# A change to a kernel

A Trainium2 kernel in raw Bass. Each change is traced through the code before it is run; then its result is given, and at the end why.

## The inputs

From the reference program:

~~~python
kernel_name = 'mk_gps_d2_gnn_r16_e1eab3'
~~~

The reference program's inputs, by name, type and shape:

~~~text
x: float32 [3125, 256]
src: int32 [50000]
dst: int32 [50000]
edge_weight: float32 [50000]
L0_gnn_W1: float32 [256, 256]
L0_gnn_b1: float32 [256]
L0_gnn_W2: float32 [256, 256]
L0_gnn_b2: float32 [256]
L0_mix_w_qkv: float32 [768, 256, 5]
L0_mix_bn_gamma: float32 [768]
L0_mix_bn_beta: float32 [768]
L0_mix_w_dw: float32 [768, 1, 5]
L0_mix_w_pw: float32 [768, 32, 1]
L0_mix_w_res: float32 [256, 512, 1]
L0_mix_b_res: float32 [256]
L0_ffn_Wr: float32 [256, 8]
L0_ffn_br: float32 [8]
L0_ffn_W1: float32 [8, 256, 512]
L0_ffn_b1: float32 [8, 512]
L0_ffn_W2: float32 [8, 512, 256]
L0_ffn_b2: float32 [8, 256]
L0_ffn_gamma: float32 [256]
L0_ffn_beta: float32 [256]
L1_gnn_W1: float32 [256, 1024]
L1_gnn_b1: float32 [1024]
L1_gnn_W2: float32 [1024, 256]
L1_gnn_b2: float32 [256]
L1_mix_kln_weight: float32 [8, 1, 32]
L1_mix_kln_bias: float32 [8, 1, 32]
L1_mix_vln_weight: float32 [8, 1, 32]
L1_mix_vln_bias: float32 [8, 1, 32]
L1_ffn_gate_w: float32 [256, 16]
L1_ffn_gate_b: float32 [16]
L1_ffn_w1: float32 [16, 256, 512]
L1_ffn_b1: float32 [16, 512]
L1_ffn_w2: float32 [16, 512, 256]
L1_ffn_b2: float32 [16, 256]
L1_ffn_gamma: float32 [256]
L1_ffn_beta: float32 [256]
~~~

## The kernel

This version passes the check below. Parts that the changes do not touch are left out, as marked.

~~~python
import math
from contextlib import ExitStack
import numpy as np
import concourse.bass as bass
from concourse import mybir
F32 = mybir.dt.float32
I32 = mybir.dt.int32
U32 = mybir.dt.uint32
BF16 = mybir.dt.bfloat16
ALU = mybir.AluOpType
ACT = mybir.ActivationFunctionType
AX = mybir.AxisListType
ds = bass.ds
P = 128
N = 3125
D = 256
KD = D // P
E = 50000
U = 5
T = -(-N // P)
NP = T * P
NI = T // U
TAIL = N - (T - 1) * P
assert T % U == 0
C = 4
GE = C * P
B = 4
G = -(-E // (GE * B)) * B
GB = G // B
W = 80
MAXR = -(-N // W)
NA = NP + P
BIG = 16384.0
LN = ("l0", "f0", "l1", "f1")
COPIES = ("l0", "f0", "f1")
COPIED = 2
CH = U * P
HALF = CH // 2
NCH = NP // CH
TD = 3 * D
KQ = TD // P
# ... lines 42 to 44 left out
TOPK = 2
TILES1 = (TOPK * N + E1 * (P - 1)) // P
PAIRS = -(-TILES1 // 2)
SLOTS = 2 * PAIRS * P
HC = 32
HEADS = D // HC
CAPACITY = float(math.ceil(N * 1.25 / E0))
MAXNORM = float(np.float32(1.0 - 1e-5))
ATANH_MAX = math.atanh(MAXNORM)
TINY = 1e-30
class Asked:
    def __init__(self, engine, asked, answered):
        self.engine, self.asked, self.answered, self.n = engine, asked, answered, 0
    def ask(self, instruction):
        self.n += 1
        instruction.then_inc(self.asked, 1)
        self.engine.wait_ge(self.answered, self.n)
    def take(self):
        self.n += 1
        self.engine.wait_ge(self.asked, self.n)
    def give(self, instruction):
        instruction.then_inc(self.answered, 1)
class Chain:
    def __init__(self, engine, semaphore):
        self.engine, self.semaphore = engine, semaphore
        self.before, self.n, self.base = 0, 0, None
    def __call__(self, instruction):
        instruction.then_inc(self.semaphore, 1)
        self.n += 1
        at = self.before + self.n
        self.engine.wait_ge(self.semaphore, at if self.base is None else self.base + at)
    def enter(self, i, per):
        self.before, self.n, self.per, self.base = self.before + self.n, 0, per, i * per
    def leave(self, times):
        assert self.n == self.per, (self.n, self.per)
        self.before, self.n, self.base = self.before + self.per * times, 0, None
def kernel_body(nc, A, out):
    with ExitStack() as ctx:
        def sb(name, shape, dt=F32):
            return ctx.enter_context(nc.sbuf_tensor(name, shape, dt))
        semaphores = {}
        def S(name):
            if name not in semaphores:
                semaphores[name] = ctx.enter_context(nc.semaphore(name))
            return semaphores[name]
        X = sb("X", [P, T, D])
        big = sb("big", [P, KD * NP + (KD + 1) * NA])
        XNT = big[:, 0:KD * NP].rearrange("p (k n) -> p k n", k=KD)
        ACC = big[:, KD * NP:KD * NP + (KD + 1) * NA].rearrange("p (k n) -> p k n", k=KD + 1)
        MB = sb("MB", [P, T, D])
        ident = sb("ident", [P, P])
        iota = sb("iota", [P, W])
        ones = sb("ones", [P, P])
# ... lines 98 to 100 left out
        before = sb("before", [P, P])
        pcol = sb("pcol", [P, 2])
        tables = sb("tables", [P, 4, (G + 1) * C])
        def table(k):
            return tables[:, k, :].rearrange("p (g c) -> p g c", c=C)
# ... lines 106 to 125 left out
        NWORK = 20640
        work = sb("work", [P, NWORK])
        PS = ctx.enter_context(nc.psum_tensor("PS", [P, 8, 512], F32))
        xn_dram = nc.dram_tensor("xn_table", (NP, D), F32).ap()
        xe_dram = nc.dram_tensor("expert_rows", (SLOTS + TOPK * P, D), F32).ap()
        xs_dram = nc.dram_tensor("xs_table", (NP, D), F32).ap()
        def areas(*sizes, start=0):
            at, found = start, []
            for n in sizes:
                found.append(work[:, at:at + n])
                at += n
            assert at <= NWORK, at
            return found
        def v3(ap, b):
            return ap.rearrange("p (a b) -> p a b", b=b)
# ... lines 141 to 144 left out
        GATHER = B * C * D + 3 * C * W
        xb = v3(gflat[:, 0:U * D], D)
        hb = v3(gflat[:, U * D:2 * U * D], D)
        mflat = MB[:, :, :].rearrange("p t d -> p (t d)")
# ... lines 149 to 166 left out
        Y = v3(areas(T * D, start=GATHER)[0], D)
# ... lines 168 to 170 left out
        f0w1_, f0w2_, f0h_, f0b1_, f0row_, gb0_, f0r_ = areas(
            TOPK * KD * F0, TOPK * 4 * D, TOPK * 4 * CH, TOPK * 4, 3 * D, 2 * D, 200, start=GATHER)
        f0w1 = f0w1_.rearrange("p (e k f) -> p e k f", e=TOPK, k=KD)
        f0w2 = f0w2_.rearrange("p (e k f) -> p e k f", e=TOPK, k=4)
# ... lines 175 to 179 left out
        wexp = f0r_[:, 122:124]
        g1w1_, g1w2_, g1h_, g1b1_, g1row_, kvp_, vwb_, kwc_, z_, = areas(
            KD * HID1, 8 * D, 8 * CH, 8, D, 4 * D, 2 * D, 8, 4 * D, start=GATHER)
# ... lines 183 to 185 left out
        kv = v3(kvp_[:, 0:D], P)
        kt1, kt2 = v3(kvp_[:, D:2 * D], P), v3(kvp_[:, 2 * D:3 * D], P)
        vwb, vbb = v3(vwb_[:, 0:D], P), v3(vwb_[:, D:2 * D], P)
        stg1 = gflat[:, 0:U * D].rearrange("p (u k n) -> p u k n", u=U, k=KD)
# ... lines 190 to 200 left out
        NTILE = 2 * PAIRS
# ... lines 202 to 220 left out
        def stage_end(eng, k):
            eng.drain().then_inc(S("stages"), 1)
            eng.wait_ge(S("stages"), 5 * k)
        def col(ap, t):
            return ap[:, ds(t, 1)]
        def tile_of(ap, t):
            return ap[:, ds(t, 1), :].rearrange("p a b -> p (a b)")
        def row(ap):
            return ap.rearrange("(a n) -> a n", a=1)
        full_groups, last_group = E // GE, E % GE
        def tiles_stats(src, i):
            nc.vector.sem_inc(S("dve_seen"), 1)
            for u in range(U):
                ins = nc.vector.bn_stats(tile_of(st, i * U + u), tile_of(src, i * U + u))
            return ins
        def ln_stats(v, ch, root, eps):
            for t in range(T):
                ins = nc.vector.bn_aggr(mv[:, t, :], st[:, t, :])
            ch(ins)
            root.ask(nc.vector.tensor_scalar(rs[:, :], mv[:, :, 1], eps, None, ALU.add))
            ch(nc.vector.reciprocal(rs[:, :], rs[:, :]))
            ch(nc.vector.scalar_tensor_tensor(out=nm[:, :], in0=mv[:, :, 0], scalar=-1.0, in1=rs[:, :],
                                              op0=ALU.mult, op1=ALU.mult))
        def root_of(fn, ap, scale=1.0):
            fn.take()
            fn.give(nc.scalar.activation(ap, ap, ACT.Sqrt, scale=scale))
        def ln_tiles_dve(v, s, scaled=None, extra=None):
            with v.Fori(0, NI) as i:
                for u in range(U):
                    t = i * U + u
                    v.wait_ge(S("ln_tp"), LN.index(s) * (T + U) + t + 1)
                    if s != "l1" and u < COPIED:
                        v.wait_ge(S("ln_mb"), COPIES.index(s) * (NI + 1) * COPIED + i * COPIED + u + 1)
                    nc.vector.tensor_scalar(xb[:, u, :], tile_of(X, t), col(rs, t), col(nm, t),
                                            ALU.mult, ALU.add).then_inc(S("ln_xb"), 1)
# ... lines 256 to 261 left out
        def ln_tiles_pe(pe, s, scaled=False, after=None):
            if s == "f0":
                nc.tensor.matmul(PS[:, 7, 0:KD], zeros[:, :], ident[:, 0:KD], start=True, stop=False, skip_group_check=True)
            nc.tensor.sem_inc(S("ln_tp"), U)
            with pe.Fori(0, NI) as i:
                for u in range(U):
                    t = i * U + u
                    pe.wait_ge(S("ln_xb"), LN.index(s) * T + t + 1)
                    pe.wait_ge(S("ln_free"), LN.index(s) * (T + U) + t + 1)
                    for k in range(KD):
                        ins = nc.tensor.transpose(PS[:, u, k * P:(k + 1) * P], xb[:, u, k * P:(k + 1) * P], ident[:, :])
                    if s == "f0":
                        for m in range(KD):
                            ins = nc.tensor.matmul(PS[:, 7, m:m + 1], xb[:, u, m * P:(m + 1) * P], ones[:, 0:1],
                                                   start=False, stop=False, skip_group_check=True)
                    if scaled:
                        pe.wait_ge(S(s + "_hb"), t + 1)
                        for k in range(KD):
                            ins = nc.tensor.transpose(PS[:, u, D + k * P:D + (k + 1) * P],
                                                      hb[:, u, k * P:(k + 1) * P], ident[:, :])
                        for m in range(KD):
                            nc.tensor.matmul(PS[:, 5 + m, 0:D], hb[:, u, m * P:(m + 1) * P], hb[:, u, :],
                                             start=False, stop=False, skip_group_check=True)
                            ins = nc.tensor.matmul(PS[:, 7, m:m + 1], hb[:, u, m * P:(m + 1) * P], ones[:, 0:1],
                                                   start=False, stop=False, skip_group_check=True)
                    ins.then_inc(S("ln_tp"), 1)
                if after is not None:
                    for u in range(U):
                        after(i, u, i * U + u)
        def ln_tiles_pool(pool, s):
            nc.gpsimd.sem_inc(S("ln_mb"), COPIED)
            with pool.Fori(0, NI) as i:
                for u in range(COPIED):
                    pool.wait_ge(S("ln_xb"), LN.index(s) * T + i * U + u + 1)
                    pool.sem_inc(S("idxs_seen"), 1)
                    nc.gpsimd.tensor_copy(tile_of(MB, i * U + u), xb[:, u, :]).then_inc(S("ln_mb"), 1)
        def ln_tiles_act(act, s, scaled=False):
            nc.scalar.sem_inc(S("ln_free"), U)
            act.wait_ge(S("norms"), ("l0", "f0", "l1", "f1").index(s) + 1)
            by, plus = (sc[:, 0, :], sc[:, 1, :]) if s == "l1" else (rs, nm)
            with act.Fori(0, NI) as i:
                for u in range(0 if s == "l1" else COPIED, U):
                    t = i * U + u
                    nc.scalar.activation(tile_of(MB, t), tile_of(X, t), ACT.Identity, bias=col(plus, t),
                                         scale=col(by, t)).then_inc(S("ln_mb_act"), 1)
                for u in range(U):
                    t = i * U + u
# ... lines 309 to 313 left out
        def table_store(sp, s, dram):
            with sp.Fori(0, NI) as i:
                if s == "l1":
                    sp.wait_ge(S("ln_mb_act"), 2 * NI * (U - COPIED) + i * U + U)
                else:
                    sp.wait_ge(S("ln_mb_act"), (i + 1) * (U - COPIED))
                    sp.wait_ge(S("ln_mb"), COPIES.index(s) * (NI + 1) * COPIED + i * COPIED + 2 * COPIED)
                sp.dma_start(dram.rearrange("(t p) d -> p t d", p=P)[:, ds(i * U, U), :],
                             MB[:, ds(i * U, U), :]).then_inc(S(s + "_table"), 16)
            sp.wait_ge(S(s + "_table"), 16 * NI)
        def gather_pool(pool, s, dram, r, b):
            for q in range(B):
                n = r * G + b * B + q
                nxt = (q + 1) % B
                pool.wait_ge(S(f"{s}_rows{nxt}"), (r * GB + b + (q + 1) // B) * (16 * C))
                nc.gpsimd.tensor_copy(idxs[:, nxt, :], tile_of(idx, b * B + q + 1)).then_inc(S(s + "_idxs"), 1)
                pool.wait_ge(S(s + "_sum"), n + 1)
                pool.wait_ge(S(s + "_idxs"), n + r + 1)
                nc.gpsimd.sem_inc(S("idxs_seen"), 1)
                for j in range(C):
                    nc.gpsimd.indirect_dma_start(
                        out=gath[:, q, j, :], out_offset=None, in_=dram,
                        in_offset=bass.IndirectOffsetOnAxis(ap=idxs[:, q, j:j + 1], axis=0),
                    ).then_inc(S(f"{s}_rows{q}"), 16)
        def first_indices(pool, s, r):
            if not isinstance(r, int):
                pool.wait_ge(S(s + "_idxs"), r * (G + 1))
                pool.sem_inc(S("idxs_seen"), 1)
            nc.gpsimd.tensor_copy(idxs[:, 0, :], tile_of(idx, 0)).then_inc(S(s + "_idxs"), 1)
        def gather_pe(pe, s, r, b, q, degrees):
            n = r * G + b * B + q
            h = q % 2
            pe.wait_ge(S(s + "_oh"), r * (G + 1) + b * B + q + 1)
            pe.wait_ge(S(f"{s}_rows{q}"), (r * GB + b + 1) * (16 * C))
            pe.wait_ge(S(s + "_added"), n + 1)
            for k in range(KD):
                for j in range(C):
                    ins = nc.tensor.matmul(PS[:, 5 + h, k * W:(k + 1) * W], gath[:, q, j, k * P:(k + 1) * P],
                                           oh[:, h, j, :], start=j == 0, stop=j == C - 1)
            if degrees:
                for j in range(C):
                    ins = nc.tensor.matmul(PS[:, 5 + h, KD * W:(KD + 1) * W], ones16[:, :], oh16[:, h, j, :],
                                           start=j == 0, stop=j == C - 1)
            ins.then_inc(S(s + "_sum"), 1)
        def windows(s, g, h, weighted):
            for j in range(C):
                at = rel[:, ds(g, 1), j:j + 1].rearrange("p a c -> p (a c)")
                wt_j = ewt[:, ds(g, 1), j:j + 1].rearrange("p a c -> p (a c)")
                if weighted:
                    nc.vector.tensor_scalar(oh16[:, h, j, :], iota[:, :], at, None, ALU.is_equal)
                    ins = nc.vector.tensor_scalar(oh[:, h, j, :], iota[:, :], at, wt_j, ALU.is_equal, ALU.mult)
                else:
                    ins = nc.vector.tensor_scalar(oh[:, h, j, :], iota[:, :], at, None, ALU.is_equal)
            ins.then_inc(S(s + "_oh"), 1)
        def gather_dve(v, s, r, b, q, weighted, step=None):
            g = b * B + q
            planes = KD + 1 if weighted else KD
            windows(s, g + 1, (q + 1) % 2, weighted)
            if step:
                step(b, q)
            v.wait_ge(S(s + "_sum"), r * G + g + 1 + B)
            start = v.value_load(base[0:1, ds(g, 1)], min_val=0, max_val=N)
            into = ACC[:, 0:planes, ds(start, W)]
            nc.vector.tensor_tensor(into, into, v3(PS[:, 5 + q % 2, 0:planes * W], W), ALU.add)\
                .then_inc(S(s + "_added"), 1)
            v.wait_ge(S(s + "_added"), r * G + g + 1 + 2)
        def next_round(v, s, r):
            nc.vector.tensor_scalar(rel[:, 0:G, :], rel[:, 0:G, :], -float(W), None, ALU.add)\
                .then_inc(S(s + "_round"), 1)
            nc.vector.tensor_scalar(base[:, :], base[:, :], float(W), float(N), ALU.add, ALU.min)\
                .then_inc(S(s + "_round"), 1)
            v.wait_ge(S(s + "_round"), r * 2 + 2)
        def gather_pool_all(pool, s, dram):
            first_indices(pool, s, 0)
            with pool.Fori(0, GB) as b:
                gather_pool(pool, s, dram, 0, b)
            more = pool.value_load(rounds[0:1, 0:1], min_val=1, max_val=MAXR)
            with pool.If(more > 1):
                with pool.Fori(1, more) as r:
                    first_indices(pool, s, r)
                    with pool.Fori(0, GB) as b:
                        gather_pool(pool, s, dram, r, b)
        def gather_pe_all(pe, s, degrees, step):
            nc.tensor.sem_inc(S(s + "_sum"), B)
            with pe.Fori(0, GB) as b:
                for q in range(B):
                    gather_pe(pe, s, 0, b, q, degrees)
                    step(b, q)
            more = pe.value_load(rounds[0:1, 0:1], min_val=1, max_val=MAXR)
            with pe.If(more > 1):
                with pe.Fori(1, more) as r:
                    with pe.Fori(0, GB) as b:
                        for q in range(B):
                            gather_pe(pe, s, r, b, q, degrees)
        def gather_dve_all(v, s, weighted, step):
            nc.vector.sem_inc(S(s + "_added"), 2)
            windows(s, 0, 0, weighted)
            with v.Fori(0, GB) as b:
                for q in range(B):
                    gather_dve(v, s, 0, b, q, weighted, step)
            next_round(v, s, 0)
            more = v.value_load(rounds[0:1, 0:1], min_val=1, max_val=MAXR)
            with v.If(more > 1):
                with v.Fori(1, more) as r:
                    windows(s, 0, 0, weighted)
                    with v.Fori(0, GB) as b:
                        for q in range(B):
                            gather_dve(v, s, r, b, q, weighted)
                    next_round(v, s, r)
        def slot(u):
            return PS[:, u % 4, 0:D]
        def slot_free(t, u):
            return t + 1 + {0: 4, 4: 1}.get(u, 0)
        def bank(u):
            return PS[:, u, 0:D]
        def up_pe(pe, s, c, weights, rhs, at0, units):
            for m, w in enumerate(weights):
                for h in range(2):
                    n = m * 2 + h
                    pe.wait_ge(S(s + "_upfree"), at0 + n + 1)
                    for k in range(KD):
                        ins = nc.tensor.matmul(PS[:, 4 + n % 4, 0:HALF], w[k], rhs(k, c * CH + h * HALF),
                                               start=k == 0, stop=k == KD - 1)
                    ins.then_inc(S(s + "_up"), 1)
        def up_act(act, s, c, units, at0, func, bias, into):
            for m in range(units // 2):
                for h in range(2):
                    n = m * 2 + h
                    act.wait_ge(S(s + "_up"), at0 + n + 1)
                    nc.scalar.activation(into(m)[:, h * HALF:(h + 1) * HALF], PS[:, 4 + n % 4, 0:HALF], func,
                                         bias=bias(m)).then_inc(S(s + "_upfree"), 1)
        def root_act(act, base, i):
            act.wait_ge(S("ln_var"), base + i + 1)
            nc.scalar.activation(rs5[:, :], rs5[:, :], ACT.Sqrt).then_inc(S("ln_root"), 1)
        def epilogue_act(act, base, i):
            root_act(act, base, i)
            act.wait_ge(S("ln_scale"), base + i + 1)
            act.sem_inc(S("act_seen"), 1)
            for u in range(U):
                ins = nc.scalar.activation(tile_of(MB, i * U + u), tile_of(MB, i * U + u), ACT.Identity,
                                           bias=nm5[:, u:u + 1], scale=rs5[:, u:u + 1])
            ins.then_inc(S("mbn"), 1)
        def epilogue_dve(v, ch, base, i, gb, last):
            v.sem_inc(S("dve_seen"), 1)
            for u in range(U):
                ins = nc.vector.bn_stats(st5[:, u, :], tile_of(MB, i * U + u))
            ch(ins)
            v.sem_inc(S("dve_seen"), 1)
            for u in range(U):
                ins = nc.vector.bn_aggr(mv5[:, u, :], st5[:, u, :])
            ch(ins)
            nc.vector.tensor_scalar(rs5[:, :], mv5[:, :, 1], 1e-5, None, ALU.add).then_inc(S("ln_var"), 1)
            v.wait_ge(S("ln_root"), base + i + 1)
            ch(nc.vector.reciprocal(rs5[:, :], rs5[:, :]))
            nc.vector.scalar_tensor_tensor(out=nm5[:, :], in0=mv5[:, :, 0], scalar=-1.0, in1=rs5[:, :],
                                           op0=ALU.mult, op1=ALU.mult).then_inc(S("ln_scale"), 1)
            v.wait_ge(S("mbn"), base + i + 1)
            mb = MB[:, ds(i * U, U), :]
            xx = X[:, ds(i * U, U), :]
            ch(nc.vector.tensor_tensor(mb, mb, gb[:, 0:1, :].to_broadcast((P, U, D)), ALU.mult))
            if last:
                ch(nc.vector.tensor_tensor(mb, mb, gb[:, 1:2, :].to_broadcast((P, U, D)), ALU.add))
            ch(nc.vector.tensor_tensor(xx, xx, mb, ALU.add))
            if last:
                v.sem_inc(S("x_final"), 1)
            else:
                ch(tiles_stats(X, i))
        EPILOGUE = 6
        @block.sync
        def _(sp):
            def load(dst, src, name):
                sp.dma_start(dst, src).then_inc(S(name), 16)
# ... lines 486 to 524 left out
            for h in range(KD):
                sp.dma_start(xe_dram.rearrange("(t p) d -> p t d", p=P)[:, :, h * P:(h + 1) * P],
                             zeros[:, :].rearrange("p (t d) -> p t d", t=1)
                             .to_broadcast((P, SLOTS // P + TOPK, P))).then_inc(S("slots_zero"), 16)
            stage_end(sp, 5)
            table_store(sp, "l1", xs_dram)
            stage_end(sp, 6)
            load(g1w1, A["g1_w1"].rearrange("(k p) o -> p k o", p=P), "w_g1")
            load(g1w2, A["g1_w2"].rearrange("(k p) o -> p k o", p=P), "w_g1")
            load(g1b1_, A["g1_b1"], "w_g1")
            load(g1row_[0:1, :], row(A["g1_b2"]), "w_g1")
            load(kwc_[:, 0:2], A["m1_kw"], "w_m1")
            load(kwc_[:, 2:4], A["m1_kb"], "w_m1")
            load(vwb_[:, 0:D], A["m1_vw"].partition_broadcast(P), "w_m1")
            load(vwb_[:, D:2 * D], A["m1_vb"].partition_broadcast(P), "w_m1")
            stage_end(sp, 7)
            stage_end(sp, 8)
            load(gate, A["f1_wg"].rearrange("(k p) e -> p k e", p=P), "w_gate")
            load(grow_[0:1, :], row(A["f1_bg"]), "w_gate")
            load(b2f[0:E1, :], A["f1_b2"], "w_gate")
            f1_w1, f1_w2 = (A[k].rearrange("e (k p) f -> p e k f", p=P) for k in ("f1_w1", "f1_w2"))
# ... lines 546 to 559 left out
            with sp.Fori(0, NI - 1) as i:
                sp.wait_ge(S("x_final"), i + 1)
                sp.dma_start(out[0:(T - U) * P, :].rearrange("(t p) d -> p t d", p=P)[:, ds(i * U, U), :],
                             X[:, ds(i * U, U), :]).then_inc(S("out"), 16)
            sp.wait_ge(S("x_final"), NI)
            sp.dma_start(out[(T - U) * P:(T - 1) * P, :].rearrange("(t p) d -> p t d", p=P),
                         X[:, T - U:T - 1, :]).then_inc(S("out"), 16)
            sp.dma_start(out[(T - 1) * P:N, :], X[0:TAIL, T - 1, :]).then_inc(S("out"), 16)
            sp.wait_ge(S("out"), 16 * (NI + 1))
        @block.gpsimd
        def _(pool):
# ... lines 571 to 586 left out
            pool.wait_ge(S("consts"), 6)
            nc.gpsimd.memset(ones[:, :], 1.0).then_inc(S("consts"), 1)
            nc.gpsimd.memset(zeros[:, :], 0.0).then_inc(S("consts"), 1)
            nc.gpsimd.memset(ones16[:, :], 1.0).then_inc(S("consts"), 1)
# ... lines 591 to 600 left out
            nc.gpsimd.memset(idx[:, G, :], 0).then_inc(S("consts"), 1)
            nc.gpsimd.memset(ACC[:, :, :], 0.0).then_inc(S("consts"), 1)
            nc.gpsimd.memset(H0T[:, :, NP:NP + P], 0.0).then_inc(S("consts"), 1)
            stage_end(pool, 1)
            ln_tiles_pool(pool, "l0")
            stage_end(pool, 2)
            gather_pool_all(pool, "g0", xn_dram)
            stage_end(pool, 3)
            stage_end(pool, 4)
            ln_tiles_pool(pool, "f0")
            nc.gpsimd.memset(ACC[:, 0:KD, :], 0.0)
            pool.wait_ge(S("w_f0n"), 32)
            pool.wait_ge(S("ln_mb_act"), 2 * NI * (U - COPIED))
            pool.wait_ge(S("ln_xb"), 2 * T)
            with pool.Fori(0, NI) as i:
                xx = X[:, ds(i * U, U), :]
                nc.gpsimd.tensor_tensor(xx, xx, gb0[:, 1:2, :].to_broadcast((P, U, D)), ALU.add)\
                    .then_inc(S("x_beta"), 1)
            stage_end(pool, 5)
            stage_end(pool, 6)
            gather_pool_all(pool, "g1", xs_dram)
            stage_end(pool, 7)
            stage_end(pool, 8)
            ln_tiles_pool(pool, "f1")
            stage_end(pool, 9)
            pool.wait_ge(S("f1_slots"), 1)
            pool.wait_ge(S("slots_zero"), 16 * KD)
            for t in range(T):
                if t >= U:
                    pool.wait_ge(S(f"f1_rows{t % U}"), t // U * 16 * TOPK)
                for k in range(TOPK):
                    nc.gpsimd.indirect_dma_start(
                        out=xe_dram, out_offset=bass.IndirectOffsetOnAxis(ap=slots[:, k, t:t + 1], axis=0),
                        in_=MB[:, t, :], in_offset=None).then_inc(S(f"f1_rows{t % U}"), 16)
            for u in range(U):
                pool.wait_ge(S(f"f1_rows{u}"), NI * 16 * TOPK)
            nc.gpsimd.sem_inc(S("f1_scattered"), 1)
            nc.gpsimd.sem_inc(S("f1_ys_free"), 2)
# ... lines 639 to 663 left out
        def _(act):
# ... lines 665 to 676 left out
            def mixer_relu(t):
                act.wait_ge(S("mix_conv"), t + 1)
                act.wait_ge(S("mix_hh"), t + 1)
                for j in range(KQ):
                    nc.scalar.activation(hh[:, 2 + j, :], PS[:, j // 4, (j % 4) * P:(j % 4 + 1) * P], ACT.Relu,
                                         bias=bnt[:, j:j + 1], scale=bns[:, j:j + 1]).then_inc(S("mix_h"), 1)
                act.wait_ge(S("mix_h"), t * KQ + KQ)
                nc.scalar.activation(hsq, hh[:, 2:8, :], ACT.Square)
# ... lines 685 to 739 left out
            def f0_up(c):
                act.wait_ge(S("f0_dn"), c * U + U)
                for e in range(TOPK):
                    up_act(act, "f0", c, 8, c * 16 + 8 * e, ACT.Gelu,
                           lambda m: f0b1_[:, 4 * e + m:4 * e + m + 1], lambda m: f0h[:, e, m, :])
# ... lines 745 to 754 left out
            for c in range(-(-T // 4)):
                act.wait_ge(S("dinv_mm"), c + 1)
                n = min(4 * P, NP - c * 4 * P)
                nc.scalar.activation(ACC[:, KD, c * 4 * P:c * 4 * P + n], PS[:, 3 + c % 2, 0:n], ACT.Copy)\
                    .then_inc(S("dinv_row"), 1)
            with act.Fori(0, T) as t:
                act.wait_ge(S("m1_c"), t + 1)
# ... lines 762 to 766 left out
            nc.scalar.sem_inc(S("g1_upfree"), 4)
            act.wait_ge(S("w_g1"), 16 * 4)
            with act.Fori(0, NCH) as c:
                act.wait_ge(S("g1_dn"), c * U + U)
# ... lines 771 to 778 left out
            def copy_xt(n, k):
                act.wait_ge(S("f1_tx"), n + 1 + 2)
                nc.scalar.activation(xt[:, k, :, :], v3(PS[:, k, 0:D], P), ACT.Copy).then_inc(S("f1_xt"), 1)
# ... lines 782 to 797 left out
        def _(pe):
# ... lines 799 to 837 left out
            def mixer_conv(t):
                for j in range(KQ):
                    for k in range(KD):
                        ins = nc.tensor.matmul(PS[:, j // 4, (j % 4) * P:(j % 4 + 1) * P],
                                               wc[:, k, j * P:(j + 1) * P], H0T[:, k, ds(t * P, P)],
                                               start=k == 0, stop=k == KD - 1)
                ins.then_inc(S("mix_conv"), 1)
            def mixer_pe(t, q):
# ... lines 846 to 864 left out
                elif q == 3:
# ... lines 866 to 871 left out
                    pe.wait_ge(S("mix_osq"), t + 1)
                    for j in range(4):
                        ins = nc.tensor.matmul(PS[:, 7, 0:1], osq[:, j, :], ones[:, 0:1], start=j == 0, stop=j == 3)
                    ins.then_inc(S("mix_ft"), 1)
            mixer_conv(0)
            nc.tensor.sem_inc(S("mix_ft"), 1)
            gather_pe_all(pe, "g0", True, mixer_pe)
            stage_end(pe, 3)
            nc.tensor.sem_inc(S("n0_mm"), U)
            pe.wait_ge(S("w_g0"), 16 * 4)
            pe.wait_ge(S("n0_brow"), 1)
            with pe.Fori(0, NI) as i:
                for u in range(U):
                    t = i * U + u
# ... lines 886 to 896 left out
            nc.tensor.matmul(PS[:, 7, 0:KD], zeros[:, :], ident[:, 0:KD], start=False, stop=True,
                             skip_group_check=True).then_inc(S("route_mm"), 1)
            pe.wait_ge(S("f0_ysum"), 1)
            pe.wait_ge(S("w_router"), 32)
            for k in range(KD):
                ins = nc.tensor.matmul(PS[0:1, 5, 0:E0], ysum[:, k:k + 1], wr[:, k, :], start=k == 0, stop=k == KD - 1)
            ins.then_inc(S("route_mm"), 1)
            pe.wait_ge(S("routed"), 1)
            nc.tensor.matmul(PS[:, 3, 0:TOPK], ones[0:1, :], r0[0:1, 8, 0:TOPK], start=True, stop=True)\
                .then_inc(S("route_mm"), 1)
            nc.tensor.sem_inc(S("f0_dn"), U)
            pe.wait_ge(S("w_f0"), 16 * 8)
            with pe.Fori(0, NCH) as c:
                for e in range(TOPK):
                    up_pe(pe, "f0", c, [[f0w1[:, e, k, m * P:(m + 1) * P] for k in range(KD)] for m in range(4)],
                          lambda k, at: XNT[:, k, ds(at, HALF)], c * 16 + 8 * e, 8)
                pe.wait_ge(S("f0_upfree"), c * 16 + 16 + 4)
                pe.wait_ge(S("f0_w2s"), 1)
                for u in range(U):
                    pe.wait_ge(S("f0_dfree"), slot_free(c * U + u, u))
                    nc.tensor.matmul(slot(u), ones[0:1, :], f0row_[0:1, 2 * D:3 * D], start=True, stop=False)
                    for e in range(TOPK):
                        for k in range(4):
                            ins = nc.tensor.matmul(slot(u), f0h[:, e, k, u * P:(u + 1) * P], f0w2[:, e, k, :],
                                                   start=False, stop=(e, k) == (TOPK - 1, 3))
                    ins.then_inc(S("f0_dn"), 1)
            stage_end(pe, 5)
            ln_tiles_pe(pe, "l1")
            stage_end(pe, 6)
            for at in range(0, D, P):
                nc.tensor.matmul(PS[:, 0, at:at + P], zeros[:, :], ident[:, :], start=at == 0, stop=False, skip_group_check=True)
                nc.tensor.matmul(PS[:, 1, at:at + P], zeros[:, :], ident[:, :], start=at == 0, stop=False, skip_group_check=True)
            nc.tensor.matmul(PS[:, 2, 0:KD], zeros[:, :], ident[:, 0:KD], start=True, stop=False, skip_group_check=True)
            nc.tensor.sem_inc(S("m1_mm"), 1)
            pe.wait_ge(S("dinv_diag"), 1)
            for c in range(-(-T // 4)):
                if c >= 2:
                    pe.wait_ge(S("dinv_row"), c - 1)
                n = min(4 * P, NP - c * 4 * P)
                nc.tensor.matmul(PS[:, 3 + c % 2, 0:n], ones[:, :], mflat[:, c * 4 * P:c * 4 * P + n],
                                 start=True, stop=True).then_inc(S("dinv_mm"), 1)
            def mixer1_pe(t, q):
                if q == 3:
                    pe.wait_ge(S("m1_z"), t + 1)
                    for m in range(KD):
                        nc.tensor.matmul(PS[:, 0, m * P:(m + 1) * P], zb[:, m * P:(m + 1) * P], zb[:, m * P:(m + 1) * P],
                                         start=False, stop=False, skip_group_check=True)
                        nc.tensor.matmul(PS[:, 2, m:m + 1], zb[:, m * P:(m + 1) * P], ones[:, 0:1],
                                         start=False, stop=False, skip_group_check=True)
                    nc.tensor.matmul(PS[:, 1, 0:D], ones[:, :], zb[:, 0:D],
                                     start=False, stop=False, skip_group_check=True).then_inc(S("m1_mm"), 1)
            gather_pe_all(pe, "g1", False, mixer1_pe)
            for b in range(2):
                nc.tensor.matmul(PS[:, b, 0:P], zeros[:, :], ident[:, :], start=False, stop=True, skip_group_check=True)
            nc.tensor.matmul(PS[:, 2, 0:KD], zeros[:, :], ident[:, 0:KD], start=False, stop=True, skip_group_check=True)
            stage_end(pe, 7)
            nc.tensor.sem_inc(S("g1_dn"), U)
            pe.wait_ge(S("w_g1"), 16 * 4)
            pe.wait_ge(S("agg"), 1)
            with pe.Fori(0, NCH) as c:
                up_pe(pe, "g1", c, [[g1w1[:, k, m * P:(m + 1) * P] for k in range(KD)] for m in range(8)],
                      lambda k, at: ACC[:, k, ds(at, HALF)], c * 16, 16)
                pe.wait_ge(S("g1_upfree"), c * 16 + 16 + 4)
                for u in range(U):
                    pe.wait_ge(S("g1_dfree"), slot_free(c * U + u, u))
                    pe.wait_ge(S("g1_stg"), c * U + u + 1)
                    nc.tensor.matmul(slot(u), ones[0:1, :], g1row_[0:1, :], start=True, stop=False)
                    for m in range(KD):
                        nc.tensor.matmul(slot(u)[:, m * P:(m + 1) * P], stg1[:, u, m, :], kv[:, m, :], start=False, stop=False)
                    for k in range(8):
                        ins = nc.tensor.matmul(slot(u), g1h[:, k, u * P:(u + 1) * P], g1w2[:, k, :],
                                               start=False, stop=k == 7)
                    ins.then_inc(S("g1_dn"), 1)
            stage_end(pe, 8)
            nc.tensor.sem_inc(S("f1_gate"), U)
            pe.wait_ge(S("w_gate"), 48)
            def gate_pe(i, u, t):
                pe.wait_ge(S("f1_stg"), t + 1)
                ins = nc.tensor.matmul(PS[:, u, D:D + E1], ones[0:1, :], grow_[0:1, :], start=True, stop=False)
                for k in range(KD):
                    ins = nc.tensor.matmul(PS[:, u, D:D + E1], stg2[:, u, k, :], gate[:, k, :],
                                           start=False, stop=k == KD - 1)
                ins.then_inc(S("f1_gate"), 1)
            ln_tiles_pe(pe, "f1", after=gate_pe)
            pe.wait_ge(S("f1_cnt"), 1)
            nc.tensor.matmul(PS[:, 5, 0:T * E1], before[:, :], cnt_, start=True, stop=True)
            nc.tensor.matmul(PS[:, 6, 0:T * E1], ones[:, :], cnt_, start=True, stop=True).then_inc(S("f1_rank"), 1)
            stage_end(pe, 9)
            pe.wait_ge(S("w_f1"), 64)
            pe.wait_ge(S("f1_b3"), 1)
            def transpose_x(n, k):
                pe.wait_ge(S(f"f1_xs{k}"), 16 + (n - k) * 8)
                for m in range(KD):
                    ins = nc.tensor.transpose(PS[:, k, m * P:(m + 1) * P], xs[:, k, m * P:(m + 1) * P], ident[:, :])
                ins.then_inc(S("f1_tx"), 1)
# ... lines 992 to 1021 left out
        def _(v):
# ... lines 1023 to 1164 left out
            ln_tiles_dve(v, "f0")
            v.wait_ge(S("route_mm"), 1)
            nc.vector.tensor_scalar(ysum, PS[:, 7, 0:KD], 1.0 / N, None, ALU.mult).then_inc(S("f0_ysum"), 1)
            v.wait_ge(S("route_mm"), 2)
            v.wait_ge(S("w_router"), 32)
            R = lambda k, n=E0: r0[0:1, k, 0:n]
# ... lines 1171 to 1186 left out
            ch(nc.vector.reciprocal(r0[0:1, 8, 0:1], R(6, 1)))
            ch(nc.vector.tensor_tensor(r0[0:1, 8, 1:2], r0[0:1, 8, 0:1], R(2, 1), ALU.mult))
            v.sem_inc(S("routed"), 1)
            v.wait_ge(S("route_mm"), 3)
            ch(nc.vector.tensor_copy(wexp, PS[:, 3, 0:TOPK]))
            v.wait_ge(S("w_f0"), 16 * 8)
            for e in range(TOPK):
                ch(nc.vector.tensor_scalar(f0w2[:, e, :, :], f0w2[:, e, :, :], wexp[:, e:e + 1], None, ALU.mult))
            ch(nc.vector.tensor_scalar(f0row_[0:1, 2 * D:3 * D], f0row_[0:1, 0:D], wexp[0:1, 0:1], None, ALU.mult))
            ch(nc.vector.scalar_tensor_tensor(out=f0row_[0:1, 2 * D:3 * D], in0=f0row_[0:1, D:2 * D],
                                              scalar=wexp[0:1, 1:2], in1=f0row_[0:1, 2 * D:3 * D],
                                              op0=ALU.mult, op1=ALU.add))
            v.sem_inc(S("f0_w2s"), 1)
            v.wait_ge(S("ln_mb"), 2 * (NI + 1) * COPIED)
            diag = v3(gflat[:, 0:NP], P)
            eye = ident[:, :].rearrange("p (a n) -> p a n", a=1).to_broadcast((P, T, P))
            ch(nc.vector.tensor_tensor(diag, v3(ACC[:, KD, 0:NP], P), eye, ALU.mult))
            ch(nc.vector.tensor_reduce(out=dinvc[:, :], in_=diag, axis=AX.X, op=ALU.add))
            nc.vector.sem_inc(S("f0_dfree"), U)
            v.wait_ge(S("w_f0n"), 32)
            v.wait_ge(S("x_beta"), NI)
            with v.Fori(0, NCH) as c:
                for u in range(U):
                    t = c * U + u
                    v.wait_ge(S("f0_dn"), t + 1 + U)
                    nc.vector.tensor_tensor(tile_of(MB, t), tile_of(MB, t), slot(u), ALU.add)\
                        .then_inc(S("f0_dfree"), 1)
                v.wait_ge(S("f0_dfree"), c * U + 2 * U)
                ch.enter(c, EPILOGUE)
                epilogue_dve(v, ch, 0, c, gb0, False)
            ch.leave(NCH)
            stage_end(v, 5)
            nc.vector.tensor_scalar(rel[:, 0:G, :], rel0[:, :, :], 0.0, None, ALU.add)
            nc.vector.tensor_copy(base[:, :], base0[:, :])
            dinv, some = dinvc[:, :], sc[:, 2, :]
            ch(nc.vector.tensor_scalar(some, dinv, 0.0, None, ALU.is_gt))
# ... lines 1223 to 1232 left out
            def mixer1_dve(t, q):
# ... lines 1234 to 1246 left out
                elif q == 2:
# ... lines 1248 to 1254 left out
                    v.wait_ge(S("m1_r"), t * 3 + 3)
                    inv = hst[:, 3, :].rearrange("p (h a) -> p h a", a=1).to_broadcast((P, HEADS, HC))
                    nc.vector.tensor_tensor(z8, z8, inv, ALU.mult).then_inc(S("m1_z"), 1)
            spread = v3(mflat[:, 0:NP], P)
            nc.vector.tensor_tensor(spread, eye, dinvc[:, :].rearrange("p (t a) -> p t a", a=1)
                                    .to_broadcast((P, T, P)), ALU.mult).then_inc(S("dinv_diag"), 1)
            gather_dve_all(v, "g1", False, mixer1_dve)
            stage_end(v, 7)
            v.wait_ge(S("w_m1"), 64)
            for m in range(KD):
                zcol = sc[:, 2, m:m + 1]
                ch(nc.vector.tensor_copy(zcol, PS[:, 2, m:m + 1]))
                ch(nc.vector.tensor_tensor(kt1[:, m, :], vwb[:, m, :], PS[:, 0, m * P:(m + 1) * P], ALU.mult))
                ch(nc.vector.scalar_tensor_tensor(out=kt1[:, m, :], in0=vbb[:, m, :], scalar=zcol, in1=kt1[:, m, :],
                                                  op0=ALU.mult, op1=ALU.add))
                ch(nc.vector.tensor_scalar(kt1[:, m, :], kt1[:, m, :], kwc_[:, m:m + 1], None, ALU.mult))
                ch(nc.vector.tensor_tensor(kt2[:, m, :], vwb[:, m, :], PS[:, 1, m * P:(m + 1) * P], ALU.mult))
                ch(nc.vector.scalar_tensor_tensor(out=kt2[:, m, :], in0=vbb[:, m, :], scalar=float(N), in1=kt2[:, m, :],
                                                  op0=ALU.mult, op1=ALU.add))
                ch(nc.vector.scalar_tensor_tensor(out=kv[:, m, :], in0=kt2[:, m, :], scalar=kwc_[:, 2 + m:3 + m],
                                                  in1=kt1[:, m, :], op0=ALU.mult, op1=ALU.add))
                ch(nc.vector.scalar_tensor_tensor(out=kv[:, m, :], in0=kv[:, m, :], scalar=1.0 / N, in1=blockones[:, :],
                                                  op0=ALU.mult, op1=ALU.mult))
                ch(nc.vector.tensor_tensor(kv[:, m, :], kv[:, m, :], ident[:, :], ALU.add))
            for k in range(KD):
                ch(nc.vector.tensor_tensor(ACC[:, k, 0:NP], ACC[:, k, 0:NP], ACC[:, KD, 0:NP], ALU.mult))
            v.sem_inc(S("agg"), 1)
            nc.vector.sem_inc(S("g1_dfree"), U)
            with v.Fori(0, NCH) as c:
                for u in range(U):
                    t = c * U + u
                    v.wait_ge(S("g1_dn"), t + 1)
                    nc.vector.tensor_copy(stg1[:, u, :, :], XNT[:, :, ds(t * P, P)]).then_inc(S("g1_stg"), 1)
                for u in range(U):
                    t = c * U + u
# ... lines 1290 to 1299 left out
            def gate_dve(i):
                for u in range(U):
                    t = i * U + u
                    v.wait_ge(S("ln_free"), 3 * (T + U) + t + 1 + U)
                    v.wait_ge(S("f1_gate"), t + 1)
                    nc.vector.tensor_copy(stg2[:, u, :, :], XNT[:, :, ds(t * P, P)]).then_inc(S("f1_stg"), 1)
                for u in range(U):
                    t = i * U + u
                    v.wait_ge(S("f1_gate"), t + 1 + U)
                    nc.vector.tensor_copy(tile_of(lg, t), PS[:, u, D:D + E1]).then_inc(S("f1_lg"), 1)
# ... lines 1310 to 1324 left out
            def by_node(ap):
                return ap.rearrange("p (t a) -> p t a", a=1).to_broadcast((P, T, E1))
            def by_expert(ap, n=T):
                return ap.rearrange("p (a e) -> p a e", a=1).to_broadcast((P, n, E1))
# ... lines 1329 to 1380 left out
            def expert_weights(n, k):
                e = v.value_load(eji[0:1, ds(n, 1)], min_val=0, max_val=E1 - 1)
                nc.vector.tensor_copy(b1s[:, k, :], tile_of(b1t, e))
                nc.vector.tensor_copy(w1s_[:, k * KD * F1:(k + 1) * KD * F1],
                                      e_w1[:, ds(e, 1), :, :].rearrange("p a k f -> p (a k f)")).then_inc(S("f1_w"), 1)
            def pick_bias(n, k):
                nc.vector.tensor_scalar(sel[0:96, k, :], ej_[0:96, ds(n, 1)].to_broadcast((96, P)),
                                        pcol[0:96, 1:2], None, ALU.is_equal).then_inc(S("f1_sel"), 1)
# ... lines 1389 to 1407 left out
            with v.Fori(0, NI) as i:
                for k in range(TOPK):
                    for u in range(U):
                        t = i * U + u
                        if k == 0:
                            v.wait_ge(S(f"f1_rows{u}"), (NI + i + 1) * 16 * TOPK)
                        ins = nc.vector.scalar_tensor_tensor(out=tile_of(MB, t), in0=cmb[:, u, k, :],
                                                             scalar=col((p1, p2)[k], t), in1=tile_of(MB, t),
                                                             op0=ALU.mult, op1=ALU.add)
                        ins.then_inc(S("f1_cmb" if k else "f1_cmb0"), 1)
                    if k == 0:
                        v.wait_ge(S("f1_cmb0"), i * U + U)
# ... lines 1420 to 1423 left out
def kernel(**inputs):
# ... lines 1425 to 1429 left out
    def by_partition(v):
        return np.swapaxes(v.reshape(*v.shape[:-1], -1, P), -1, -2)
# ... lines 1432 to 1448 left out
    dram = {k: nc.dram_tensor(f"in_{k}", v.shape, mybir.dt.from_np(v.dtype), kind="ExternalInput").ap()
            for k, v in laid.items()}
    out = nc.dram_tensor("out_x", (N, D), F32, kind="ExternalOutput").ap()
# ... lines 1452 to 1455 left out
~~~

## The check

Each version is built for the chip and then run in the instruction-level simulator with its race detector on. The run must end, and the outputs must be finite and agree with the reference within bounds. A version can fail by a data race, a semaphore race, a deadlock, NaN or inf, wrong values, a read of memory that it has not written, or a refusal by the build. The simulator fills memory that was never written with NaN and refuses most reads of bytes that still belong to an earlier tile. The race detector takes semaphore waits and drains, with what follows from them, as order. Queue order serves between TensorE's matmuls and transposes, except in the row-tile case below; on another engine it does not order a compute instruction's write after an earlier compute instruction's read, whatever the distance. It also counts as data races, when nothing orders them, two engines on one PSUM bank and 32-partition quadrant, reads included; two matmuls from different row tiles of one tiling mode into one bank and quadrant; and two Pool instructions in which different Q7 cores both read or both write the same 16 partitions, the cores being counted from each operand's start partition. A wait on an engine's compute instruction covers its earlier compute instructions. Most reads of SBUF or PSUM bytes last written under another tensor's name are refused, padding included.

## Change 1, to the kernel above

~~~diff
--- before.py
+++ after.py
@@ -394,7 +394,6 @@
                     with pool.Fori(0, GB) as b:
                         gather_pool(pool, s, dram, r, b)
         def gather_pe_all(pe, s, degrees, step):
-            nc.tensor.sem_inc(S(s + "_sum"), B)
             with pe.Fori(0, GB) as b:
                 for q in range(B):
                     gather_pe(pe, s, 0, b, q, degrees)
@@ -532,7 +531,7 @@
             load(g1w1, A["g1_w1"].rearrange("(k p) o -> p k o", p=P), "w_g1")
             load(g1w2, A["g1_w2"].rearrange("(k p) o -> p k o", p=P), "w_g1")
             load(g1b1_, A["g1_b1"], "w_g1")
-            load(g1row_[0:1, :], row(A["g1_b2"]), "w_g1")
+            load(g1row_, A["g1_b2"].partition_broadcast(P), "w_g1")
             load(kwc_[:, 0:2], A["m1_kw"], "w_m1")
             load(kwc_[:, 2:4], A["m1_kb"], "w_m1")
             load(vwb_[:, 0:D], A["m1_vw"].partition_broadcast(P), "w_m1")
@@ -609,8 +608,13 @@
             stage_end(pool, 4)
             ln_tiles_pool(pool, "f0")
             nc.gpsimd.memset(ACC[:, 0:KD, :], 0.0)
+            pool.wait_ge(S("f0_brow"), 2)
+            pool.wait_ge(S("ln_mb_act"), 2 * NI * (U - COPIED))
+            with pool.Fori(0, NI) as i:
+                mb = MB[:, ds(i * U, U), :]
+                nc.gpsimd.tensor_tensor(mb, mb, f0row_[:, 0:D].rearrange("p (a d) -> p a d", a=1)
+                                        .to_broadcast((P, U, D)), ALU.add).then_inc(S("x_beta"), 1)
             pool.wait_ge(S("w_f0n"), 32)
-            pool.wait_ge(S("ln_mb_act"), 2 * NI * (U - COPIED))
             pool.wait_ge(S("ln_xb"), 2 * T)
             with pool.Fori(0, NI) as i:
                 xx = X[:, ds(i * U, U), :]
@@ -620,6 +624,11 @@
             stage_end(pool, 6)
             gather_pool_all(pool, "g1", xs_dram)
             stage_end(pool, 7)
+            pool.wait_ge(S("w_g1"), 16 * 4)
+            with pool.Fori(0, NI) as i:
+                xx = X[:, ds(i * U, U), :]
+                nc.gpsimd.tensor_tensor(xx, xx, g1row_.rearrange("p (a d) -> p a d", a=1).to_broadcast((P, U, D)), ALU.add)\
+                    .then_inc(S("x_beta"), 1)
             stage_end(pool, 8)
             ln_tiles_pool(pool, "f1")
             stage_end(pool, 9)
@@ -875,6 +884,7 @@
                     ins.then_inc(S("mix_ft"), 1)
             mixer_conv(0)
             nc.tensor.sem_inc(S("mix_ft"), 1)
+            nc.tensor.sem_inc(S("g0_sum"), B)
             gather_pe_all(pe, "g0", True, mixer_pe)
             stage_end(pe, 3)
             nc.tensor.sem_inc(S("n0_mm"), U)
@@ -906,6 +916,9 @@
                 .then_inc(S("route_mm"), 1)
             nc.tensor.sem_inc(S("f0_dn"), U)
             pe.wait_ge(S("w_f0"), 16 * 8)
+            pe.wait_ge(S("f0_brow"), 1)
+            nc.tensor.matmul(PS[:, 2, 0:D], ones[0:1, :], f0row_[0:1, 2 * D:3 * D], start=True, stop=True)\
+                .then_inc(S("route_mm"), 1)
             with pe.Fori(0, NCH) as c:
                 for e in range(TOPK):
                     up_pe(pe, "f0", c, [[f0w1[:, e, k, m * P:(m + 1) * P] for k in range(KD)] for m in range(4)],
@@ -914,11 +927,10 @@
                 pe.wait_ge(S("f0_w2s"), 1)
                 for u in range(U):
                     pe.wait_ge(S("f0_dfree"), slot_free(c * U + u, u))
-                    nc.tensor.matmul(slot(u), ones[0:1, :], f0row_[0:1, 2 * D:3 * D], start=True, stop=False)
                     for e in range(TOPK):
                         for k in range(4):
                             ins = nc.tensor.matmul(slot(u), f0h[:, e, k, u * P:(u + 1) * P], f0w2[:, e, k, :],
-                                                   start=False, stop=(e, k) == (TOPK - 1, 3))
+                                                   start=(e, k) == (0, 0), stop=(e, k) == (TOPK - 1, 3))
                     ins.then_inc(S("f0_dn"), 1)
             stage_end(pe, 5)
             ln_tiles_pe(pe, "l1")
@@ -928,13 +940,6 @@
                 nc.tensor.matmul(PS[:, 1, at:at + P], zeros[:, :], ident[:, :], start=at == 0, stop=False, skip_group_check=True)
             nc.tensor.matmul(PS[:, 2, 0:KD], zeros[:, :], ident[:, 0:KD], start=True, stop=False, skip_group_check=True)
             nc.tensor.sem_inc(S("m1_mm"), 1)
-            pe.wait_ge(S("dinv_diag"), 1)
-            for c in range(-(-T // 4)):
-                if c >= 2:
-                    pe.wait_ge(S("dinv_row"), c - 1)
-                n = min(4 * P, NP - c * 4 * P)
-                nc.tensor.matmul(PS[:, 3 + c % 2, 0:n], ones[:, :], mflat[:, c * 4 * P:c * 4 * P + n],
-                                 start=True, stop=True).then_inc(S("dinv_mm"), 1)
             def mixer1_pe(t, q):
                 if q == 3:
                     pe.wait_ge(S("m1_z"), t + 1)
@@ -945,6 +950,14 @@
                                          start=False, stop=False, skip_group_check=True)
                     nc.tensor.matmul(PS[:, 1, 0:D], ones[:, :], zb[:, 0:D],
                                      start=False, stop=False, skip_group_check=True).then_inc(S("m1_mm"), 1)
+            nc.tensor.sem_inc(S("g1_sum"), B)
+            pe.wait_ge(S("dinv_diag"), 1)
+            for c in range(-(-T // 4)):
+                if c >= 2:
+                    pe.wait_ge(S("dinv_row"), c - 1)
+                n = min(4 * P, NP - c * 4 * P)
+                nc.tensor.matmul(PS[:, 3 + c % 2, 0:n], ones[:, :], mflat[:, c * 4 * P:c * 4 * P + n],
+                                 start=True, stop=True).then_inc(S("dinv_mm"), 1)
             gather_pe_all(pe, "g1", False, mixer1_pe)
             for b in range(2):
                 nc.tensor.matmul(PS[:, b, 0:P], zeros[:, :], ident[:, :], start=False, stop=True, skip_group_check=True)
@@ -952,20 +965,21 @@
             stage_end(pe, 7)
             nc.tensor.sem_inc(S("g1_dn"), U)
             pe.wait_ge(S("w_g1"), 16 * 4)
-            pe.wait_ge(S("agg"), 1)
             with pe.Fori(0, NCH) as c:
+                pe.wait_ge(S("agg"), c + 1)
                 up_pe(pe, "g1", c, [[g1w1[:, k, m * P:(m + 1) * P] for k in range(KD)] for m in range(8)],
                       lambda k, at: ACC[:, k, ds(at, HALF)], c * 16, 16)
                 pe.wait_ge(S("g1_upfree"), c * 16 + 16 + 4)
+                pe.wait_ge(S("kv"), 1)
                 for u in range(U):
                     pe.wait_ge(S("g1_dfree"), slot_free(c * U + u, u))
                     pe.wait_ge(S("g1_stg"), c * U + u + 1)
-                    nc.tensor.matmul(slot(u), ones[0:1, :], g1row_[0:1, :], start=True, stop=False)
-                    for m in range(KD):
-                        nc.tensor.matmul(slot(u)[:, m * P:(m + 1) * P], stg1[:, u, m, :], kv[:, m, :], start=False, stop=False)
                     for k in range(8):
                         ins = nc.tensor.matmul(slot(u), g1h[:, k, u * P:(u + 1) * P], g1w2[:, k, :],
-                                               start=False, stop=k == 7)
+                                               start=k == 0, stop=k == 7)
+                        for m in range(KD if k == 0 else 0):
+                            nc.tensor.matmul(slot(u)[:, m * P:(m + 1) * P], stg1[:, u, m, :], kv[:, m, :],
+                                             start=False, stop=False)
                     ins.then_inc(S("g1_dn"), 1)
             stage_end(pe, 8)
             nc.tensor.sem_inc(S("f1_gate"), U)
@@ -1190,13 +1204,16 @@
             v.wait_ge(S("route_mm"), 3)
             ch(nc.vector.tensor_copy(wexp, PS[:, 3, 0:TOPK]))
             v.wait_ge(S("w_f0"), 16 * 8)
+            ch(nc.vector.tensor_scalar(f0row_[0:1, 2 * D:3 * D], f0row_[0:1, 0:D], wexp[0:1, 0:1], None, ALU.mult))
+            nc.vector.scalar_tensor_tensor(out=f0row_[0:1, 2 * D:3 * D], in0=f0row_[0:1, D:2 * D],
+                                           scalar=wexp[0:1, 1:2], in1=f0row_[0:1, 2 * D:3 * D],
+                                           op0=ALU.mult, op1=ALU.add).then_inc(S("f0_brow"), 1)
             for e in range(TOPK):
-                ch(nc.vector.tensor_scalar(f0w2[:, e, :, :], f0w2[:, e, :, :], wexp[:, e:e + 1], None, ALU.mult))
-            ch(nc.vector.tensor_scalar(f0row_[0:1, 2 * D:3 * D], f0row_[0:1, 0:D], wexp[0:1, 0:1], None, ALU.mult))
-            ch(nc.vector.scalar_tensor_tensor(out=f0row_[0:1, 2 * D:3 * D], in0=f0row_[0:1, D:2 * D],
-                                              scalar=wexp[0:1, 1:2], in1=f0row_[0:1, 2 * D:3 * D],
-                                              op0=ALU.mult, op1=ALU.add))
+                ins = nc.vector.tensor_scalar(f0w2[:, e, :, :], f0w2[:, e, :, :], wexp[:, e:e + 1], None, ALU.mult)
+            ch(ins)
             v.sem_inc(S("f0_w2s"), 1)
+            v.wait_ge(S("route_mm"), 4)
+            nc.vector.tensor_copy(f0row_[:, 0:D], PS[:, 2, 0:D]).then_inc(S("f0_brow"), 1)
             v.wait_ge(S("ln_mb"), 2 * (NI + 1) * COPIED)
             diag = v3(gflat[:, 0:NP], P)
             eye = ident[:, :].rearrange("p (a n) -> p a n", a=1).to_broadcast((P, T, P))
@@ -1213,6 +1230,7 @@
                         .then_inc(S("f0_dfree"), 1)
                 v.wait_ge(S("f0_dfree"), c * U + 2 * U)
                 ch.enter(c, EPILOGUE)
+                v.wait_ge(S("x_beta"), NI + c + 1)
                 epilogue_dve(v, ch, 0, c, gb0, False)
             ch.leave(NCH)
             stage_end(v, 5)
@@ -1260,6 +1278,10 @@
                                     .to_broadcast((P, T, P)), ALU.mult).then_inc(S("dinv_diag"), 1)
             gather_dve_all(v, "g1", False, mixer1_dve)
             stage_end(v, 7)
+            for c in range(NCH):
+                acc = ACC[:, 0:KD, c * CH:(c + 1) * CH]
+                nc.vector.tensor_tensor(acc, acc, ACC[:, KD:KD + 1, c * CH:(c + 1) * CH].to_broadcast((P, KD, CH)),
+                                        ALU.mult).then_inc(S("agg"), 1)
             v.wait_ge(S("w_m1"), 64)
             for m in range(KD):
                 zcol = sc[:, 2, m:m + 1]
@@ -1276,10 +1298,9 @@
                 ch(nc.vector.scalar_tensor_tensor(out=kv[:, m, :], in0=kv[:, m, :], scalar=1.0 / N, in1=blockones[:, :],
                                                   op0=ALU.mult, op1=ALU.mult))
                 ch(nc.vector.tensor_tensor(kv[:, m, :], kv[:, m, :], ident[:, :], ALU.add))
-            for k in range(KD):
-                ch(nc.vector.tensor_tensor(ACC[:, k, 0:NP], ACC[:, k, 0:NP], ACC[:, KD, 0:NP], ALU.mult))
-            v.sem_inc(S("agg"), 1)
+            v.sem_inc(S("kv"), 1)
             nc.vector.sem_inc(S("g1_dfree"), U)
+            v.wait_ge(S("x_beta"), 3 * NI)
             with v.Fori(0, NCH) as c:
                 for u in range(U):
                     t = c * U + u
~~~

### Trace

1. Hunks in order.
 - `gather_pe_all` loses its `sem_inc` of `_sum` by B=4. It returns as a line before the g0 call and another before the g1 call.
 - `g1row_` is loaded on 128 partitions.
 - Pool in stage 5: a new loop adds `f0row_[:, 0:D]` to MB with `x_beta` increments, after a wait `f0_brow` >= 2. The `ln_mb_act` wait moves up.
 - Pool in stage 8: a new loop adds `g1row_` to X.
 - PE f0: a bias matmul into bank 2 and `route_mm` 4. The per-tile bias matmul goes and `start` moves to (0,0).
 - PE g1: the dinv block moves below `mixer1_pe`. `agg` is waited per chunk, a new `kv` semaphore appears, and the slot group is reordered.
 - DVE: the f0 bias row is built first, then f0w2, then a copy of bank 2. `x_beta` waits are NI+c+1 and 3*NI. `agg` is split over NCH chunks.

2. Constants: T=25, U=5, NI=5, CH=640, NP=3200, NCH=5, COPIED=2, TOPK=2.

3. `_sum`. Both callers have their `sem_inc` before the gather, so each still gets 4. For g1 it now precedes `pe.wait_ge(S("dinv_diag"), 1)`, so Pool may gather earlier. Does the earlier gather overwrite anything live? Its target is `gath` at the head of work. The DVE work behind `dinv_diag` writes `spread`, a view of MB. The earlier gflat users (`xb` and `diag` among them) lie before stage ends, and xs_dram is complete after `table_store` and stage end 6. Nothing printed overlaps. Lines 1223 to 1232 are left out.

4. Moved dinv block. `mixer1_pe` is only a definition, so the PE order is zero matmuls, `m1_mm`, `g1_sum`, dinv, gather. Banks 3 and 4, `dinv_row` and `dinv_mm` are unchanged.

5. f0 bias, dependency circle. DVE writes row 2D:3D and raises `f0_brow` to 1. PE, after `routed` and `w_f0`, waits 1, multiplies into bank 2 and raises `route_mm` to 4 (previous values 1, 2, 3). DVE scales f0w2, raises `f0_w2s`, waits 4, copies, and raises `f0_brow` to 2. Pool goes on. None of these waits on a later one, so no cycle exists.

6. Bank 2 before the matmul. The f0 transposes used banks 0 to 4; is the reader of tile 22 done? The reading lines of `ln_tiles_act` are left out. Bank 3 already receives the `route_mm` 3 matmul after `routed`, and any order that finishes the bank-3 read covers the engine's earlier bank-2 read, if the same engine reads both. Bank 2 afterwards: PE first writes slot(2) after `f0_dfree` >= 3. DVE adds that 5 only after `ch(...tensor_reduce...)`, whose wait covers the earlier copy out of bank 2. Ordered.

7. The f0row bytes. The copy writes 0:D on all partitions. The read of `f0row_[0:1, 0:D]` was chained with a wait; the read of D:2D is disjoint; PE reads 2D:3D. Partitions 1 to 127 are written by the copy before Pool reads them. `ones[0:1, :]` as the stationary operand broadcasts the row, so the value is w0*b0+w1*b1 for every node, as before. In the f0w2 loop the two instructions are disjoint and the wait on the last covers both.

8. Slot groups. In f0, (0,0) starts and (1,3) stops over 256 columns. In g1, k=0 starts the whole slot, the two `kv` matmuls then add to halves whose bits are set, and k=7 stops; `ins` is still the k=7 matmul, so `g1_dn` fires at the end. The Trainium skill's PSUM page has a non-first matmul add where the bit is set, so the sums hold.

9. `x_beta`. Pool increments in three blocks: MB 1..5, X 6..10, g1 X 11..15. DVE waits 5 before touching MB, NI+c+1 = 6, 8, 10 at c=0, 2, 4 before `xx`, and 15 before the g1 loop. All increments come from one engine, and each threshold meets the intended iteration.

10. Writers of MB before the Pool loop. ACT tiles: `ln_mb_act` >= 2*5*3 = 30 covers l0 and f0. Pool's own copies: is the last pair, tiles 20 and 21, ordered before i=4 reads and rewrites it? DVE in f0 waits `ln_mb` up to 12+8+2 = 22, which is the 8 copies of i=0..3 after the lead of 2. The wait for 24 comes on DVE only after `f0_brow` reaches 2. So no printed semaphore covers tiles 20 and 21; only Pool's own queue does. Lines left out of `ln_tiles_dve` could add one.

11. Does that matter? Both instructions start at partition 0 on 128 partitions, so each Q7 core rereads its own 16 partitions. The Trainium skill's GPSIMD page says a core starts N+1 once its share of N is finished, and warns only of reads across cores. Between them stand one memset and four tensor_tensors. The copy does not read MB, so this is read and write after a write, not the write-after-read that the check names as never ordered. The check does not say outright that queue order serves here; a residual risk remains.

12. Pool stage 8. X was last touched before stage end 7; `w_g1` >= 64 covers four loads, still four. `g1row_` is its own 256-column area inside GATHER+12048 = 17104 of 20640. DVE writes X only after 15. Whether slot goes straight into X sits in left-out lines 1290 to 1299. The printed code has the residual via `ident` in `kv` and X as the accumulator of later stages, which agrees with adding the bias to X.

13. `agg`. Each chunk multiplies planes 0 and 1 by plane KD over 640 columns; five chunks cover 0:3200. PE at c waits c+1 and reads only chunk c. Plane KD was written by ACT before stage end 7. With `agg` early, PE fills banks 4 to 7 while DVE reads banks 0, 1 and 2. Slot writes to banks 0 to 3 wait for `kv`, raised after the final chained wait. No bank is shared meanwhile.

14. Weighing: counts, banks and values agree, and no cycle appears. The riskiest new access is Pool's in-place add on MB tiles 20 and 21. It is closed by same-core order behind five intervening Pool instructions rather than by a semaphore. If the detector refuses that, the first failure would be a data race. The forecast is a pass, with that doubt.

Verdict before the run: it passes the check (chance of passing: 57 in 100).

### Result

The version failed with a data race.

~~~text
RaceCondition: Single-core race (core 0)
READ(MB) without proper synchronization with prior op WRITE(MB) which is Pool instruction #551, but this READ is only synchronized with Pool instructions through #550.
Prior Instruction I-660 :  PL TensorCopy out=[dt.float32@MB_set:R[Pool_tmp_665][[6400, 128], [1, 256]]] in=[dt.float32@work_set:[[20640, 128], [1, 256]]]  update:S[ln_mb]++1
Current Instruction I-690 :  PL TensorTensor out=[dt.float32@MB_set:R[Pool_tmp_697][[6400, 128], [1, 1280]]] in=[dt.float32@MB_set:R[Pool_tmp_697][[6400, 128], [1, 1280]], dt.float32@work_set+14280:[[20640, 128], [0, 5], [1, 256]]] op=AluOpType.add  update:S[x_beta]++1
~~~

## Trying a fix

Steps 10 and 11 found it: no semaphore covered Pool's last `ln_mb` copies. I-690 (`x_beta`) reads MB written by I-660, Pool instruction #551, with order only through #550. Pool must wait for its own `ln_mb` total, 2 * (5 + 1) * 2 = 24, before that loop.

~~~diff
--- before.py
+++ after.py
@@ -610,4 +610,5 @@
             nc.gpsimd.memset(ACC[:, 0:KD, :], 0.0)
             pool.wait_ge(S("f0_brow"), 2)
+            pool.wait_ge(S("ln_mb"), 2 * (NI + 1) * COPIED)
             pool.wait_ge(S("ln_mb_act"), 2 * NI * (U - COPIED))
             with pool.Fori(0, NI) as i:
~~~

The count reaches 24 exactly when the f0 copies finish: 12 from l0, a lead of 2 and ten copies. The wait therefore covers every copy before the in-place add, and the f1 increments come after it. The copies depend on nothing behind the wait, so no cycle arises. What remains is a fault the race hid: the bank 2 matmul after left-out readers, or the earlier `g1_sum` gather. Both look ordered. Chance of passing: 85 in 100.

The patched version passed the check.

The run confirms that order on all ten f0 copies removes the race, and that neither the bank 2 matmul nor the earlier `g1_sum` fails the check; the patched version was not run on a chip. The patch adds the order that the message found missing and keeps the whole change. It only makes Pool wait until its own copies, which stand earlier in its queue, have completed. Of the two steps that the try credits, only step 10 found the gap; step 11 excused it. No other printed place shows the slip, and no hunk was tested alone.

## Why change 1 failed

The rule comes from the check: waits and drains, with what follows from them, make order, and between compute instructions queue order is granted only for TensorE's matmuls and transposes, except in the row-tile case. The run shows that this includes a Pool read after a Pool write.

Before the change, the first adds into MB after the f0 copies ran on DVE, behind its own wait for the full `ln_mb` count.

Chip harm is not settled: each Q7 core rereads its own partitions, and the Trainium skill's GPSIMD page warns of different cores.

The trace in hindsight. Step 11 went wrong. Step 10 had the gap exactly: "no printed semaphore covers tiles 20 and 21; only Pool's own queue does". Step 11 then excused it as "read and write after a write, not the write-after-read that the check names as never ordered", and step 14 called it "closed by same-core order behind five intervening Pool instructions".

Step 11 kept a residual risk and step 14 a doubt, but the forecast of a pass still leaned on queue order that the check does not grant to Pool. Intervening instructions are neither a wait nor a drain.

The printed code showed the need: DVE had `v.wait_ge(S("ln_mb"), 2 * (NI + 1) * COPIED)` ahead of its MB adds. The change put an MB add on Pool in front of them, behind waits on `f0_brow` and `ln_mb_act` only.

The other recounted numbers stand: 30 for `ln_mb_act`, 6, 8, 10 and 15 for `x_beta`, 17104 for the end of the g1 areas.

To carry over. When an in-place update is moved to the engine that also wrote the data, check that a wait or a drain orders the update after that engine's final writes, either directly or through another engine that waited for them; on Pool, queue order and intervening instructions do not count as order for this detector. Compare the counts that existing waits reach with the full count (here 22 against 24).
